# A change to a kernel

A Trainium2 kernel in raw Bass. Each change is traced through the code before it is run; then its result is given, and at the end why.

## The inputs

From the reference program:

~~~python
kernel_name = 'mk_seq_postln_d2_jaxref_r8_00c114'
~~~

The reference program's inputs, by name, type and shape:

~~~text
L0_attn_x: float32 [2, 1024, 256]
L0_attn_in_proj_w: float32 [1160, 256]
L0_attn_conv_w: float32 [640, 4]
L0_attn_conv_b: float32 [640]
L0_attn_dt_bias: float32 [8]
L0_attn_A_log: float32 [8]
L0_attn_D: float32 [8]
L0_attn_norm_w: float32 [512]
L0_attn_out_proj_w: float32 [256, 512]
L0_ffn_w1: float32 [704, 256]
L0_ffn_w2: float32 [704, 256]
L0_ffn_w3: float32 [256, 704]
L1_attn_W_qkv: float32 [256, 8192]
L1_attn_W_z: float32 [256, 4096]
L1_attn_W_b: float32 [256, 32]
L1_attn_W_a: float32 [256, 32]
L1_attn_conv_weight: float32 [8192, 4]
L1_attn_dt_bias: float32 [32]
L1_attn_A_log: float32 [32]
L1_attn_norm_w: float32 [128]
L1_attn_W_out: float32 [4096, 256]
L1_ffn_gate_w: float32 [704, 256]
L1_ffn_up_w: float32 [704, 256]
L1_ffn_down_w: float32 [256, 704]
L1_ffn_gate_s: float32 [704]
L1_ffn_up_s: float32 [704]
L1_ffn_down_s: float32 [256]
~~~

## The kernel

This version passes the check below. Parts that the changes do not touch are left out, as marked.

~~~python
from contextlib import ExitStack, contextmanager
import numpy as np
import concourse.bass as bass
from concourse import mybir
F32 = mybir.dt.float32
BF16 = mybir.dt.bfloat16
F32R = mybir.dt.float32r
ALU = mybir.AluOpType
ACT = mybir.ActivationFunctionType
AX = mybir.AxisListType.X
P = 128
B, L, D = 2, 1024, 256
KT = D // P
N = B * L
W = 512
C = 128
NC = L // C
TAPS = 4
FAR = -30000.0
DI, DS, MH, HD = 512, 64, 8, 64
MIN = 2 * DI + 2 * DS + MH
FF = 704
FT = -(-FF // P)
HK, HV = 16, 32
R = HV // HK
U = NC * R
# ... lines 27 to 31 left out
def stage(nc, *names):
    with ExitStack() as ctx:
        sems = [ctx.enter_context(nc.semaphore(n)) for n in names]
# ... lines 35 to 41 left out
def last(ap, n):
    p, w = ap.shape
    return ap.unsqueeze(2).to_broadcast([p, w, n])
def constants(nc, k, banks):
    with stage(nc, "zeroed", "selected", "blocks_drawn", "below_ready", "below_copied") as (
            block, zeroed, selected, blocks_drawn, below_ready, below_copied):
        @block.gpsimd
        def _(pool):
# ... lines 50 to 59 left out
            pool.memset(k.eps6[:, :], 1e-6).then_inc(zeroed, 1)
# ... lines 61 to 80 left out
            pe.wait_ge(blocks_drawn, 1)
            pe.matmul(banks[0][:, 0:P], k.block_of[:, :], k.block_after[:, :], start=True,
                      stop=True).then_inc(below_ready, 1)
        @block.vector
# ... lines 85 to 90 stand in the diff
        sb = lambda n, s: ctx.enter_context(nc.sbuf_tensor(f"{part}_{n}", s, F32))
        d = sb("ln_d", [P, 3, KT, W])
        sq = sb("ln_sq", [P, 2, KT, W])
        std = sb("ln_std", [P, 2, W])
        inv = sb("ln_inv", [P, W])
        with stage(nc, "mean_ready", "centred", "squared", "var_ready", "std_ready", "inv_ready",
                   "written") as (block, mean_ready, centred, squared, var_ready, std_ready,
                                  inv_ready, written):
            @block.tensor
            def _(pe):
                for g in range(G + 1):
                    if g < G:
# ... lines 103 to 108 left out
                    if g >= 1:
                        v = g - 1
                        pe.wait_ge(squared, v + 1)
                        if v >= 2:
                            pe.wait_ge(std_ready, v - 1)
# ... lines 114 to 118 left out
            def _(act):
                for g in range(G):
# ... lines 121 to 125 left out
                    if g >= 2:
                        act.wait_ge(inv_ready, g - 1)
                    act.activation(std[:, g % 2, :], banks[2 + g % 2][:, :], ACT.Sqrt,
                                   bias=k.eps5[:, :]).then_inc(std_ready, 1)
            @block.vector
            def _(dve):
                for g in range(G + 1):
                    if g < G:
# ... lines 134 to 136 left out
                        dve.tensor_tensor(d[:, g % 3, :, :], r[:, :, g * W:(g + 1) * W],
                                          mid(banks[g % 2][:, :], KT), ALU.subtract).then_inc(centred, 1)
                    if g >= 1:
                        v = g - 1
                        dve.wait_ge(std_ready, v + 1)
                        if v >= 1:
                            dve.wait_ge(written, v)
                        dve.reciprocal(inv[:, :], std[:, v % 2, :]).then_inc(inv_ready, 1)
                        dve.wait_ge(inv_ready, v + 1)
                        dve.tensor_tensor(x[:, :, v * W:(v + 1) * W], d[:, v % 3, :, :],
                                          mid(inv[:, :], KT), ALU.mult).then_inc(written, 1)
def ffn(nc, k, banks, x, r, part, w_up, w_gate, w_down, ternary, scales=None):
    G = N // W
    with ExitStack() as ctx:
        sb = lambda n, s, dt=F32: ctx.enter_context(nc.sbuf_tensor(f"{part}_{n}", s, dt))
# ... lines 152 to 165 left out
        gs, us, ds = (sb("ffn_gs", [P, FT]), sb("ffn_us", [P, FT]), sb("ffn_ds", [P, KT]))
        with stage(nc, "zeroed", "loaded") as (block, zeroed, loaded):
# ... lines 168 to 173 left out
            def _(sp):
                for w, src in zip(whole, (w_gate, w_up)):
                    sp.dma_start(w[:, :, 0:FF], src.rearrange("(k p) f -> p k f", p=P)).then_inc(loaded, 16)
                full = FF // P * P
                wd = whole[2]
                sp.dma_start(wd[:, 0:FT - 1, :],
                             w_down[0:full, :].rearrange("(k p) f -> p k f", p=P)).then_inc(loaded, 16)
                sp.wait_ge(zeroed, 1)
                sp.dma_start(wd[0:FF - full, FT - 1, :], w_down[full:FF, :]).then_inc(loaded, 16)
# ... lines 183 to 188 left out
        if ternary:
# ... lines 190 to 193 left out
            with stage(nc, "sized", "summed", "halved", "rounded", "compared") as (
# ... lines 195 to 206 left out
                def _(dve):
                    dve.wait_ge(summed, 1)
                    dve.tensor_scalar(half[:, 0, :], banks[0][:, 0:3], 0.5 / (FF * D), 0.5e-8,
                                      ALU.mult, ALU.add).then_inc(halved, 1)
                    dve.wait_ge(halved, 1)
                    dve.tensor_scalar(half[:, 1, :], half[:, 0, :], -1.0, None, ALU.mult).then_inc(halved, 1)
                    dve.wait_ge(halved, 2)
                    for i, w in enumerate(whole):
# ... lines 215 to 220 left out
                        dve.tensor_tensor(flat(weights[i]), above[:, :], below[:, :], ALU.subtract).then_inc(rounded, 1)
        with stage(nc, "x_high", "x_split", "products", "gated", "hidden", "h_high", "h_split", "down_ready",
                   "added") as (block, x_high, x_split, products, gated, hidden, h_high, h_split, down_ready, added):
            cols = lambda g: slice(g * W, (g + 1) * W)
# ... lines 225 to 254 left out
            def _(act):
                def take_x(g):
                    if g >= 2:
                        act.wait_ge(products, FT * (g - 1))
                    act.activation(xs[:, g % 2, 0, :, :], x[:, :, cols(g)], ACT.Copy).then_inc(x_high, 1)
                def take_h(s):
# ... lines 261 to 264 left out
                    act.activation(hs[:, g % 2, 0, f, :], h[:, s % 4, :], ACT.Copy).then_inc(h_high, 1)
                if ternary:
                    take_x(0)
                for s in range(G * FT):
# ... lines 269 to 275 left out
                    else:
                        act.activation(sg[:, s % 3, :], src, ACT.Silu, scale=gs[:, f:f + 1]).then_inc(gated, 1)
# ... lines 278 to 284 left out
            def _(pool):
                for s in range(G * FT if ternary else 0):
# ... lines 287 to 290 left out
                    pool.tensor_tensor(hs[:, g % 2, 1, f, :], h[:, s % 4, :], hs[:, g % 2, 0, f, :].bitcast(F32),
                                       ALU.subtract).then_inc(h_split, 1)
            @block.vector
            def _(dve):
                def split_x(g):
                    dve.wait_ge(x_high, g + 1)
                    dve.tensor_tensor(xs[:, g % 2, 1, :, :], x[:, :, cols(g)], xs[:, g % 2, 0, :, :].bitcast(F32),
                                      ALU.subtract).then_inc(x_split, 1)
                if ternary:
                    split_x(0)
                for g in range(G + 1):
                    if g < G:
                        for f in range(FT):
# ... lines 304 to 310 left out
                            if ternary:
                                dve.tensor_tensor(out, sg[:, s % 3, :], up, ALU.mult).then_inc(hidden, 1)
                            else:
                                dve.scalar_tensor_tensor(out=out, in0=up, scalar=us[:, f:f + 1],
                                                         in1=sg[:, s % 3, :], op0=ALU.mult,
                                                         op1=ALU.mult).then_inc(hidden, 1)
                            if ternary and f == 2 and g + 1 < G:
                                split_x(g + 1)
                    if g >= 1:
                        v = g - 1
                        for o in range(KT):
# ... lines 322 to 325 left out
                            else:
                                dve.scalar_tensor_tensor(out=r[:, o, cols(v)], in0=banks[6 + o][:, :],
                                                         scalar=ds[:, o:o + 1], in1=x[:, o, cols(v)],
                                                         op0=ALU.mult, op1=ALU.add).then_inc(added, 1)
def projected_conv(nc, pairs, raw, steps, plain=()):
    S, T = len(steps), len(steps) + len(plain)
    with stage(nc, "product", "evacuated", "tapped", "ready", "chained") as (
# ... lines 333 to 345 left out
        def _(act):
# ... lines 347 to 350 left out
            for s, (w, cols, taps, bias, out) in enumerate(steps):
# ... lines 352 to 359 left out
                else:
                    act.activation(out, src, ACT.Identity, scale=taps[:, TAPS - 1:TAPS],
                                   bias=bias).then_inc(evacuated, 1)
# ... lines 363 to 372 left out
        def _(dve):
            n = 0
            for s, (w, cols, taps, bias, out) in enumerate(steps):
                m = w.shape[2]
                dve.wait_ge(evacuated, s + 1)
                for j in range(TAPS - 1):
                    if j:
                        dve.wait_ge(chained, n)
                    ins = dve.scalar_tensor_tensor(out=out, in0=raw[0:m, s % 2, j:j + L],
# ... lines 382 to 389 left out
def mamba_scalars(nc, k, banks, t, x):
    both = lambda ap: ap.rearrange("p (c b h) -> p c b h", b=B, h=MH)
    bias = t.per_head[:, 0, :].unsqueeze(1).unsqueeze(1).to_broadcast([P, NC, B, MH])
# ... lines 393 to 433 left out
def load_chunk(sp, t, x, i, staged):
    for b in range(B):
        cols = bass.ds(i * C + b * L, C)
# ... lines 437 to 444 left out
def mamba_chunk(nc, k, banks, t, x, i, following):
# ... lines 446 to 448 left out
    with stage(nc, "current", "grams_ready", "spans_ready", "G_ready", "b_ready", "z_ready", "z_gated", "turned",
# ... lines 450 to 468 left out
        def _(pe):
# ... lines 470 to 472 left out
            for b in range(B):
                at = B * C + b * DS
# ... lines 475 to 534 left out
        def _(dve):
# ... lines 536 to 563 left out
            for b in range(B):
                dve.wait_ge(y_step, 2 * B + b + 1)
                dve.wait_ge(z_gated, b + 1)
                dve.tensor_tensor(t.yc[:, b, :], t.yc[:, b, :], t.sz[:, b, :], ALU.mult).then_inc(y_ready, 1)
            for b in range(B):
                dve.tensor_tensor(heads(t.S[:, b, :]), heads(t.S[:, b, :]), last(t.cur[0:DS, b, ALL_M, :], HD),
                                  ALU.mult).then_inc(S_scaled, 1)
# ... lines 571 to 574 left out
            dve.wait_ge(std_ready, 1)
            dve.reciprocal(t.sd[:, 1, :], t.sd[:, 0, :]).then_inc(inv_ready, 1)
            dve.wait_ge(inv_ready, 1)
            for b in range(B):
                dve.tensor_scalar(t.yc[:, b, :], t.yc[:, b, :], t.sd[:, 1, b:b + 1], None, ALU.mult).then_inc(normed, 1)
# ... lines 580 to 584 left out
def mamba(nc, k, banks, pairs, x, r, a):
    with ExitStack() as ctx:
        sb = lambda n, s: ctx.enter_context(nc.sbuf_tensor(n, s, F32))
        w = sb("m_w", [P, KT, MIN])
        wo = sb("m_wo", [P, DI // P, D])
# ... lines 590 to 598 left out
        with stage(nc, "loaded", "decayed") as (block, loaded, decayed):
            @block.sync
            def _(sp):
                sp.dma_start(w[:, :, :], a.in_proj.rearrange("(k p) f -> p k f", p=P)).then_inc(loaded, 16)
                sp.dma_start(wo[:, :, :], a.out_proj.rearrange("(k p) f -> p k f", p=P)).then_inc(loaded, 16)
# ... lines 604 to 621 left out
        for t in range(6):
            m, at = (P, DI + P * t) if t < 4 else (DS, 2 * DI + DS * (t - 4))
# ... lines 624 to 669 left out
def delta_scalars(nc, k, banks, t, a, ctx_sb):
    HH = 2 * HV
    with stage(nc, "projected", "moved", "softened", "soft_done", "log_ready", "sums_ready", "exps_ready",
# ... lines 673 to 687 left out
        def _(dve):
# ... lines 689 to 698 left out
            dve.tensor_tensor(t.g[:, :, :], t.u[:, 2, :, :], mid(t.nega[:, :], NC), ALU.mult).then_inc(log_ready, 1)
# ... lines 700 to 704 left out
        def _(act):
            act.wait_ge(moved, 1)
            act.activation(t.beta[:, :, :], t.beta[:, :, :], ACT.Exp, scale=-1.0).then_inc(beta_exp, 1)
            act.activation(t.u[:, 1, :, :], t.u[:, 0, :, :], ACT.Abs).then_inc(softened, 1)
            act.wait_ge(softened, 1)
            act.activation(t.u[:, 1, :, :], t.u[:, 1, :, :], ACT.Exp, scale=-1.0).then_inc(softened, 1)
            act.wait_ge(softened, 2)
            act.activation(t.u[:, 1, :, :], t.u[:, 1, :, :], ACT.Ln, bias=k.ones[:, 0:1]).then_inc(softened, 1)
# ... lines 713 to 715 left out
BETA, UPTO, AFTER, ALL = range(4)
units = lambda m: m[:, :, :, :].rearrange("p c r l -> p (c r) l")
flat = lambda m, g: units(m)[:, 4 * g:4 * g + 4, :].rearrange("p u l -> p (u l)")
cut = lambda m, c: m[:, c * C:(c + 1) * C]
GR = U // 4
row = lambda m, h: m[bass.ds(h, 1)]
def invert(nc, k, banks, t, a, h, following):
    with stage(nc, "product", "moved", "added", "loaded", "weights_loaded") as (
# ... lines 724 to 728 left out
        mine = {True: [n for n, (s, g) in enumerate(order) if plan[s][3] is not None],
# ... lines 730 to 735 left out
        def _(sp):
            sp.dma_start(t.q2[:, :], t.q[:, :]).then_inc(loaded, 16)
            sp.dma_start(t.wo[:, :, :], row(a.w_out, h).rearrange("o p k f -> p (o k) f")).then_inc(weights_loaded, 16)
# ... lines 739 to 742 left out
        def _(pe):
            for n, (s, g) in enumerate(order):
# ... lines 745 to 757 left out
                mm.then_inc(product, 1)
        @block.scalar
        def _(act):
            for n in mine[False]:
                s, g = order[n]
                act.wait_ge(product, n + 1)
                act.activation(flat(plan[s][2], g), banks[n % 8][:, :], ACT.Copy).then_inc(moved, 1)
        @block.vector
        def _(dve):
            for n in mine[True]:
                s, g = order[n]
                dve.wait_ge(product, n + 1)
# ... lines 770 to 774 left out
            wo = t.wo[:, :, :].rearrange("p r d -> p (r d)")
# ... lines 776 to 779 left out
def evacuate(act, t, s, src, out):
    act.activation(t.raw[:, s % 2, TAPS - 1:], src, ACT.Copy)
    return act.activation(out, src, ACT.Copy, scale=t.taps[:, s, TAPS - 1:TAPS])
def tap(dve, t, s, j, out):
    return dve.scalar_tensor_tensor(out=out, in0=t.raw[:, s % 2, j:j + L], scalar=t.taps[:, s, j:j + 1],
                                    in1=out, op0=ALU.mult, op1=ALU.add)
def scan_and_conv(nc, k, banks, t, h, scan, conv):
    pair = lambda bank: bank[:, 0:R * P]
    grouped = lambda ap: ap.rearrange("p (r l) -> p r l", r=R)
    with stage(nc, "cleared", "new_values", "values_moved", "off_ready", "off_moved", "state_add",
               "state_scaled", "state_ready", "diag_ready", "summed", "gated", "squared",
               "product", "evacuated", "chained", "tapped", "silu_done", "squares_ready", "norms_ready",
               "logd_ready") as (
            block, cleared, new_values, values_moved, off_ready, off_moved, state_add,
            state_scaled, state_ready, diag_ready, summed, gated, squared,
            product, evacuated, chained, tapped, silu_done, squares_ready, norms_ready, logd_ready):
        outs = (t.q[:, :], t.key[:, :], t.v[:, 0, :])
        slot = (1, 0)
        conv_pair = lambda s: t.pairs[2 + s % 2]
# ... lines 799 to 810 stand in the diff
                s, j, kt = i // 4, i // 2 % 2, i % 2
                if i == 8:
                    pe.wait_ge(evacuated, 1)
                mm = pe.matmul(conv_pair(s)[:, j * W:(j + 1) * W], t.w[:, kt, s * P:(s + 1) * P],
                               t.x[:, kt, j * W:(j + 1) * W], start=kt == 0, stop=kt == KT - 1)
                if i % 4 == 3:
                    mm.then_inc(product, 1)
            def norms(s):
                pe.wait_ge(evacuated, 2)
                pe.wait_ge(squares_ready, 2 - s)
                for c in range(NC):
                    at = slot[s] * NC + c
                    mm = pe.matmul(banks[6][:, at:at + 1], cut(t.sq[:, slot[s], :], c), k.ones[:, 0:1],
# ... lines 824 to 866 left out
        def _(act):
            def square(c):
# ... lines 869 to 871 left out
                for r in range(R):
                    ins = act.activation(t.junk[:, r, :], t.y[:, c, r, :], ACT.Square,
                                         accum_out=t.ss[:, c * R + r:c * R + r + 1])
                ins.then_inc(squared, 1)
# ... lines 876 to 881 left out
            for c in range(NC):
                if scan:
# ... lines 884 to 886 left out
                    act.activation(t.Un[:, :, :].rearrange("p r l -> p (r l)"), pair(banks[0]),
                                   ACT.Copy).then_inc(values_moved, 1)
# ... lines 889 to 891 left out
                    for r in range(R):
                        ins = act.activation(t.off[:, r, :], banks[1][:, r * P:(r + 1) * P], ACT.Copy,
                                             scale=t.mine[:, UPTO, c, r:r + 1])
                    ins.then_inc(off_moved, 1)
# ... lines 896 to 899 left out
                if conv and c in (1, 2, 4):
                    s = (1, 2, 4).index(c)
                    act.wait_ge(product, s + 1)
                    evacuate(act, t, s, conv_pair(s), outs[s]).then_inc(evacuated, 1)
# ... lines 904 to 908 left out
        def _(dve):
# ... lines 910 to 914 left out
            for c in range(NC):
                if scan:
# ... lines 917 to 920 left out
                    dve.tensor_tensor(t.S[:, :, :], t.S[:, :, :], last(t.mine[:, ALL, c, :], P),
                                      ALU.mult).then_inc(state_scaled, 1)
# ... lines 923 to 929 left out
                    dve.scalar_tensor_tensor(out=t.y[:, c, :, :].rearrange("p r l -> p (r l)"),
                                             in0=t.y[:, c, :, :].rearrange("p r l -> p (r l)"),
                                             scalar=t.inv[:, 1, c:c + 1], in1=banks[3][:, R * P:2 * R * P],
                                             op0=ALU.mult, op1=ALU.mult).then_inc(gated, 1)
                if conv:
                    for s, j in taps_at[c]:
                        if j == 0:
                            dve.wait_ge(evacuated, s + 1)
                        else:
                            dve.wait_ge(chained, n)
                        ins = tap(dve, t, s, j, outs[s])
                        if j < TAPS - 2:
                            ins.then_inc(chained, 1)
                            n += 1
                        else:
                            ins.then_inc(tapped, 1)
# ... lines 946 to 949 left out
def front_and_tail(nc, k, banks, t, a, h, front, tail):
    with stage(nc, "mine_ready", "roots", "spans_ready", "G_ready", "grams", "E_ready", "P_ready", "TT_cleared",
               "chain", "blocks_out", "blocks_in", "inverse_cleared", "solve_step", "solved", "back_out", "back_in",
               "product", "evacuated", "chained", "tapped", "silu_done", "K_turned", "K_read", "V_turned", "V_read",
               "std_ready", "inv_ready", "normed", "y_turned", "y_moved", "z_ready", "z_moved", "out_ready",
               "added") as (
            block, mine_ready, roots, spans_ready, G_ready, grams, E_ready, P_ready, TT_cleared,
# ... lines 957 to 963 stand in the diff
                pool.memset(t.TT[:, :, :, :], 0.0).then_inc(TT_cleared, 1)
# ... lines 965 to 975 stand in the diff
        def _(sp):
            if front:
                sp.wait_ge(E_ready, NC)
                for r in range(NBL):
                    rows = slice(r * BL, (r + 1) * BL)
                    sp.dma_start(a.scratch[0, :, r, :, :].rearrange("u j i -> j u i"),
                                 units(t.E)[rows, :, rows]).then_inc(blocks_out, 16)
# ... lines 983 to 995 left out
        def _(act):
            if front:
                for j in range(NC // 2):
                    act.wait_ge(spans_ready, j + 1)
# ... lines 1000 to 1013 stand in the diff
                    act.activation(t.yT[:, :, 2 * g * C:2 * (g + 1) * C].rearrange("p r (c l) -> p c r l", l=C),
# ... lines 1015 to 1020 stand in the diff
                        act.activation(t.v[:, 1, :], t.v[:, 1, :], ACT.Silu).then_inc(silu_done, 1)
                    act.wait_ge(z_ready, s + 1)
                    r, j = divmod(s, L // W)
                    act.activation(t.z[:, r, j * W:(j + 1) * W], banks[6 + s % 2][:, :], ACT.Silu).then_inc(z_moved, 1)
        @block.tensor
# ... lines 1026 to 1033 stand in the diff
                    mm = pe.matmul(bank[:, c % 4 * C:(c % 4 + 1) * C], cut(t.key, c), cut(rhs, c), start=True, stop=True)
                mm.then_inc(grams, 1)
            def turn_keys(half):
                for c in range(4):
                    mm = pe.transpose(cut(banks[half], c), cut(t.key, 4 * half + c), k.ident[:, :])
                mm.then_inc(K_turned, 1)
            def v_part(i):
                j, kt = divmod(i, KT)
                mm = pe.matmul(t.pairs[1][:, j * W:(j + 1) * W], t.w[:, kt, 3 * P:4 * P],
                               t.x[:, kt, j * W:(j + 1) * W], start=kt == 0, stop=kt == KT - 1)
                if i == KT * L // W - 1:
                    mm.then_inc(product, 1)
            def z_part(s):
                r, j = divmod(s, L // W)
                if s >= 2:
                    pe.wait_ge(z_moved, s - 1)
                for kt in range(KT):
                    mm = pe.matmul(banks[6 + s % 2][:, :], t.w[:, kt, (4 + r) * P:(5 + r) * P],
                                   t.x[:, kt, j * W:(j + 1) * W], start=kt == 0, stop=kt == KT - 1)
                mm.then_inc(z_ready, 1)
            if front:
# ... lines 1055 to 1059 left out
                span(3)
                gram(0, banks[4], t.q)
                gram(1, banks[5], t.q)
                pe.wait_ge(G_ready, NC // 2)
# ... lines 1064 to 1073 stand in the diff
                for g in range(GR):
                    pe.wait_ge(normed, g + 1)
                    if g >= 2:
                        pe.wait_ge(y_moved, g - 1)
                    for j in range(4):
                        mm = pe.transpose(banks[4 + g % 2][:, j * C:(j + 1) * C], units(t.y)[:, 4 * g + j, :],
# ... lines 1080 to 1105 stand in the diff
            def link(ins):
                nonlocal n
                n += 1
                ins.then_inc(chain, 1)
                dve.wait_ge(chain, n)
            if front:
                dve.reciprocal(t.inv[:, 0, :], t.norm[:, 0, :])
                for j, src in enumerate((t.beta, t.upto_exp, t.after_exp, t.all_exp)):
                    ins = dve.tensor_copy(t.mine[:, j, :, :], src[:, :, bass.ds(R * h, R)])
                ins.then_inc(mine_ready, 1)
                dve.wait_ge(mine_ready, 1)
                link(dve.tensor_tensor(t.sc[:, 0, :, :], t.mine[:, BETA, :, :], last(t.inv[:, 0, :], R), ALU.mult))
                dve.tensor_scalar(t.sc[:, 1, :, :], t.sc[:, 0, :, :], -1.0, None, ALU.mult)
                dve.tensor_tensor(t.sc[:, 2, :, :], t.sc[:, 0, :, :], t.mine[:, AFTER, :, :], ALU.mult)
                link(dve.tensor_scalar(t.sc[:, 3, :, :], t.mine[:, UPTO, :, :], -1.0, None, ALU.mult))
                for c in range(NC):
                    dve.wait_ge(grams, c // 4 + 1)
                    dve.wait_ge(G_ready, c // 2 + 1)
                    for r in range(R):
                        ins = dve.scalar_tensor_tensor(out=t.E[:, c, r, :], in0=cut(banks[2 + c // 4], c % 4),
# ... lines 1126 to 1131 stand in the diff
                        ins = dve.scalar_tensor_tensor(out=t.PT[:, c, r, :], in0=cut(banks[4 + c // 4], c % 4),
                                                       scalar=t.sc[:, 0, c, r:r + 1], in1=t.G[:, c, r, :],
                                                       op0=ALU.mult, op1=ALU.mult)
                ins.then_inc(P_ready, 1)
# ... lines 1136 to 1149 stand in the diff
                    if j:
                        dve.wait_ge(chained, j)
                    tap(dve, t, 3, j, t.v[:, 1, :]).then_inc(chained if j < TAPS - 2 else tapped, 1)
            if tail:
                for s in range(KT * L // W):
# ... lines 1155 to 1167 stand in the diff
    dve.memset(t.inverse[:, 0, :], 0.0).then_inc(cleared, 1)
    dve.wait_ge(cleared, 1)
    dve.memset(t.inverse[:, 0, ::BL + 1], 1.0).then_inc(cleared, 1)
    dve.wait_ge(cleared, 2)
    dve.wait_ge(blocks_in, 16)
    n = 0
    for i in range(1, BL):
        prod = t.prod[:, 0:i * i].rearrange("p (k j) -> p k j", j=i)
        dve.tensor_tensor(prod, tt[:, 0:i, 0:i],
                          ebt[:, 0:i, i:i + 1].rearrange("p j o -> p (o j)").unsqueeze(1).to_broadcast([P, i, i]),
                          ALU.mult).then_inc(solve_step, 1)
# ... lines 1179 to 1185 left out
def delta(nc, k, banks, pairs, x, a):
    t = Names()
    with ExitStack() as ctx:
        sb = lambda n, s: ctx.enter_context(nc.sbuf_tensor("d_" + n, s, F32))
        t.x, t.acc = sb("x", [P, KT, L]), sb("acc", [P, KT, L])
        t.wba, t.heads, t.nega, t.nw = sb("wba", [P, KT, 2 * HV]), sb("heads", [P, 2, HV]), sb("nega", [P, HV]), sb("nw", [P, 1])
        t.beta, t.g, t.upto_exp, t.after_exp, t.all_exp = (
            sb(n, [P, NC, HV]) for n in ("beta", "g", "upto", "after", "all"))
        t.u = sb("u", [P, 3, NC, HV])
        t.w, t.taps, t.wo = sb("w", [P, KT, 6 * P]), sb("taps", [P, 4, TAPS]), sb("wo", [P, R, D])
        t.raw = sb("raw", [P, 2, TAPS - 1 + L])
# ... lines 1197 to 1217 stand in the diff
        with stage(nc, "loaded", "decayed") as (block, loaded, decayed):
            @block.sync
            def _(sp):
                sp.dma_start(t.wba[:, :, :], a.w_ba.rearrange("(k p) f -> p k f", p=P)).then_inc(loaded, 16)
# ... lines 1222 to 1229 left out
            def _(dve):
                dve.memset(t.raw[:, :, 0:TAPS - 1], 0.0)
                dve.wait_ge(decayed, 1)
                dve.tensor_scalar(t.nega[:, :], t.nega[:, :], -1.0, None, ALU.mult)
# ... lines 1234 to 1236 left out
        with nc.Fori(0, B) as b:
            with stage(nc, "copied") as (block, copied):
                @block.vector
                def _(dve):
                    dve.tensor_copy(t.x[:, :, :], x[:, :, bass.ds(b * L, L)]).then_inc(copied, 1)
# ... lines 1242 to 1250 left out
            front_and_tail(nc, k, banks, t, a, 0, front=True, tail=False)
            with nc.Fori(0, HK - 1) as h:
                invert(nc, k, banks, t, a, h, h + 1)
                scan_and_conv(nc, k, banks, t, h + 1, scan=True, conv=True)
                front_and_tail(nc, k, banks, t, a, h + 1, front=True, tail=True)
            invert(nc, k, banks, t, a, HK - 1, None)
            scan_and_conv(nc, k, banks, t, None, scan=True, conv=False)
            front_and_tail(nc, k, banks, t, a, None, front=False, tail=True)
            with stage(nc, "copied") as (block, copied):
                @block.vector
                def _(dve):
                    dve.tensor_copy(x[:, :, bass.ds(b * L, L)], t.acc[:, :, :])
def program(nc, a, parts="mfdg"):
    k = Names()
    with ExitStack() as ctx:
# ... lines 1266 to 1271 stand in the diff
        x = sb("x", [P, KT, N])
        k.psum = ctx.enter_context(nc.psum_tensor("psum", [P, 8, W], F32))
        banks = [k.psum[:, i, :] for i in range(8)]
        pairs = [k.psum[:, 2 * i:2 * i + 2, :].rearrange("p j l -> p (j l)") for i in range(4)]
# ... lines 1276 to 1281 left out
        if "m" in parts:
            with nc.sbuf_tensor("r", [P, KT, N], F32) as r:
                mamba(nc, k, banks, pairs, x, r, a)
                layernorm(nc, k, banks, r, x, "mamba")
        if "f" in parts:
            with nc.sbuf_tensor("r2", [P, KT, N], F32) as r:
# ... lines 1288 to 1292 left out
        if "g" in parts:
            with nc.sbuf_tensor("r3", [P, KT, N], F32) as r:
# ... lines 1295 to 1301 left out
def layout(i):
# ... lines 1303 to 1313 left out
    cols = lambda v, p=P: np.ascontiguousarray(np.resize(v, (-(-len(v) // p), p)).T)
# ... lines 1315 to 1351 left out
~~~

## The check

Each version is built for the chip and then run in the instruction-level simulator with its race detector on. The run must end, and the outputs must be finite and agree with the reference within bounds. A version can fail by a data race, a semaphore race, a deadlock, NaN or inf, wrong values, a read of memory that it has not written, or a refusal by the build. The simulator fills memory that was never written with NaN and refuses most reads of bytes that still belong to an earlier tile.

## Change 1, to the kernel above

~~~diff
--- before.py
+++ after.py
@@ -85,6 +85,7 @@
         def _(dve):
             dve.wait_ge(below_ready, 1)
             dve.tensor_copy(k.later_block[:, :], banks[0][:, 0:P])
+            dve.tensor_copy(k.after_r[:, :], k.after[:, :])
 def layernorm(nc, k, banks, r, x, part):
     G = r.shape[2] // W
     with ExitStack() as ctx:
@@ -799,12 +800,18 @@
         @block.gpsimd
         def _(pool):
             if conv:
-                pool.tensor_copy(t.logd[:, :, :], t.g[:, :, bass.ds(R * h, R)]).then_inc(logd_ready, 1)
+                pool.tensor_copy(t.logd[:, 0, :, :], t.g[:, :, bass.ds(R * h, R)]).then_inc(logd_ready, 1)
                 pool.wait_ge(logd_ready, 1)
+                pool.tensor_copy(t.logd_high[:, :, :], t.logd[:, 0, :, :]).then_inc(logd_ready, 1)
+                pool.wait_ge(logd_ready, 2)
+                high = t.logd_high[:, :, :].bitcast(F32)
+                pool.tensor_tensor(t.logd[:, 1, :, :], t.logd[:, 0, :, :], high, ALU.subtract).then_inc(logd_ready, 1)
+                pool.wait_ge(logd_ready, 3)
                 for c in range(NC):
-                    for r in range(R):
-                        pool.tensor_scalar(t.gU[:, c, r, :], k.upto[:, :], t.logd[:, c, r:r + 1], 1.0,
-                                           ALU.mult, ALU.mult)
+                    for n, part in enumerate((high, t.logd[:, 1, :, :])):
+                        for r in range(R):
+                            pool.tensor_scalar(t.gU[:, n, c, r, :], k.upto[:, :], part[:, c, r:r + 1], 1.0,
+                                               ALU.mult, ALU.mult)
         @block.tensor
         def _(pe):
             def quarter(i):
@@ -957,7 +964,7 @@
             chain, blocks_out, blocks_in, inverse_cleared, solve_step, solved, back_out, back_in,
             product, evacuated, chained, tapped, silu_done, K_turned, K_read, V_turned, V_read,
             std_ready, inv_ready, normed, y_turned, y_moved, z_ready, z_moved, out_ready, added):
-        span_bank = (0, 1, 6, 7)
+        span_bank, out_bank = (0, 1, 6, 7), (4, 5, 2, 3)
         @block.gpsimd
         def _(pool):
             if front:
@@ -965,11 +972,13 @@
                 for c in range(NC):
                     pool.wait_ge(E_ready, c + 1)
                     pool.tensor_tensor(t.LT[:, c, :, :], t.E[:, c, :, :], mid(k.later_block[:, :], R), ALU.mult)
-                for c in range(NC):
-                    if c % 4 == 0:
-                        pool.wait_ge(K_read, c // 4 + 1)
-                    for r in range(R):
-                        for out, j in ((t.eK, 3), (t.Kd, 2)):
+                for out, j in ((t.Kd, 2), (t.eK, 3)):
+                    if j == 3:
+                        pool.wait_ge(P_ready, 1)
+                    for c in range(NC):
+                        if j == 2 and c % 4 == 0:
+                            pool.wait_ge(K_read, c // 4 + 1)
+                        for r in range(R):
                             pool.tensor_scalar(out[:, c, r, :], cut(t.tokens, c), t.sc[:, j, c, r:r + 1], 1.0,
                                                ALU.mult, ALU.mult)
         @block.sync
@@ -1000,14 +1009,17 @@
                     act.activation(t.G[:, 2 * j:2 * j + 2, :, :].rearrange("p c r l -> p (c r l)"),
                                    banks[span_bank[j]][:, :], ACT.Exp).then_inc(G_ready, 1)
                 act.activation(t.root[:, :, :], t.norm[:, :, :], ACT.Sqrt).then_inc(roots, 1)
-            if tail:
-                act.activation(t.std[:, :], t.ss[:, :], ACT.Sqrt, scale=1.0 / P, bias=k.eps6[:, :]).then_inc(std_ready, 1)
-            if front:
                 for half in range(2):
                     act.wait_ge(K_turned, half + 1)
                     act.activation(t.tokens[:, half * W:(half + 1) * W], banks[half][:, :], ACT.Copy).then_inc(K_read, 1)
-                act.wait_ge(product, 1)
-                evacuate(act, t, 3, t.pairs[1], t.v[:, 1, :]).then_inc(evacuated, 1)
+            if tail:
+                act.activation(t.std[:, :], t.ss[:, :], ACT.Sqrt, scale=1.0 / P, bias=k.eps6[:, :]).then_inc(std_ready, 1)
+                act.wait_ge(inv_ready, 1)
+                for g in range(GR):
+                    for u in range(4 * g, 4 * g + 4):
+                        ins = act.activation(units(t.y)[:, u, :], units(t.y)[:, u, :], ACT.Copy,
+                                             scale=t.rstd[:, u:u + 1])
+                    ins.then_inc(normed, 1)
             if tail:
                 for g in range(GR):
                     act.wait_ge(y_turned, g + 1)
@@ -1015,6 +1027,8 @@
                                    banks[4 + g % 2][:, :].rearrange("p (c r l) -> p c r l", r=R, l=C),
                                    ACT.Copy).then_inc(y_moved, 1)
             if front:
+                act.wait_ge(product, 1)
+                evacuate(act, t, 3, t.pairs[1], t.v[:, 1, :]).then_inc(evacuated, 1)
                 for s in range(R * L // W):
                     if s == 2:
                         act.wait_ge(tapped, 1)
@@ -1026,8 +1040,10 @@
         def _(pe):
             def span(j):
                 bank = banks[span_bank[j]]
-                pe.matmul(bank[:, :], k.after[:, :], t.gU[:, 2 * j:2 * j + 2, :, :].rearrange("p c r l -> p (c r l)"),
-                          start=True, stop=False)
+                for n in range(2):
+                    pe.matmul(bank[:, :], k.after_r[:, :],
+                              t.gU[:, n, 2 * j:2 * j + 2, :, :].rearrange("p c r l -> p (c r l)"),
+                              start=n == 0, stop=False)
                 pe.matmul(bank[:, :], k.identb[:, :], k.far[:, :], start=False, stop=True).then_inc(spans_ready, 1)
             def gram(half, bank, rhs):
                 for c in range(half * 4, half * 4 + 4):
@@ -1064,10 +1080,10 @@
                 turn_keys(0)
                 turn_keys(1)
                 z_part(0)
-                z_part(1)
                 pe.wait_ge(E_ready, NC)
                 for i in range(KT * L // W):
                     v_part(i)
+                z_part(1)
             if tail:
                 if front:
                     pe.wait_ge(P_ready, 1)
@@ -1080,26 +1096,27 @@
                                           k.ident[:, :])
                     mm.then_inc(y_turned, 1)
             if tail:
-                if front:
-                    pe.wait_ge(evacuated, 1)
                 pe.wait_ge(y_moved, GR)
                 for s in range(KT * L // W):
                     j, o = divmod(s, KT)
+                    if front and s == 2:
+                        pe.wait_ge(evacuated, 1)
                     for r in range(R):
-                        mm = pe.matmul(banks[2 + s][:, :], t.wo[:, r, o * P:(o + 1) * P],
+                        mm = pe.matmul(banks[out_bank[s]][:, :], t.wo[:, r, o * P:(o + 1) * P],
                                        t.yT[:, r, j * W:(j + 1) * W], start=r == 0, stop=r == R - 1)
                     mm.then_inc(out_ready, 1)
             if front:
                 z_part(2)
-                z_part(3)
                 pe.wait_ge(K_read, 2)
                 pe.wait_ge(silu_done, 1)
-                for c in range(NC):
-                    if c >= 2:
-                        pe.wait_ge(V_read, c - 1)
-                    for r in range(R):
-                        mm = pe.transpose(banks[c % 2][:, r * C:(r + 1) * C], cut(t.v[:, r, :], c), k.ident[:, :])
+                for m in range(NC // 2):
+                    if m >= 2:
+                        pe.wait_ge(V_read, m - 1)
+                    for u in range(2 * R):
+                        mm = pe.transpose(cut(banks[m % 2], u), cut(t.v[:, u % R, :], 2 * m + u // R), k.ident[:, :])
                     mm.then_inc(V_turned, 1)
+                    if m == 1:
+                        z_part(3)
         @block.vector
         def _(dve):
             n = 0
@@ -1126,6 +1143,10 @@
                                                        scalar=t.sc[:, 1, c, r:r + 1], in1=t.G[:, c, r, :],
                                                        op0=ALU.mult, op1=ALU.mult)
                     ins.then_inc(E_ready, 1)
+            if tail:
+                dve.wait_ge(std_ready, 1)
+                dve.reciprocal(t.rstd[:, :], t.std[:, :]).then_inc(inv_ready, 1)
+            if front:
                 for c in range(NC):
                     dve.wait_ge(grams, 3 + c // 4)
                     for r in range(R):
@@ -1136,14 +1157,6 @@
                 dve.wait_ge(roots, 1)
                 link(dve.reciprocal(t.inv[:, 1, :], t.root[:, 1, :]))
                 dve.tensor_scalar(t.inv[:, 1, :], t.inv[:, 1, :], P ** -0.5, None, ALU.mult)
-            if tail:
-                dve.wait_ge(std_ready, 1)
-                dve.reciprocal(t.rstd[:, :], t.std[:, :]).then_inc(inv_ready, 1)
-                dve.wait_ge(inv_ready, 1)
-                for g in range(GR):
-                    dve.tensor_tensor(units(t.y)[:, 4 * g:4 * g + 4, :], units(t.y)[:, 4 * g:4 * g + 4, :],
-                                      last(t.rstd[:, 4 * g:4 * g + 4], P), ALU.mult).then_inc(normed, 1)
-            if front:
                 solve(dve, t, inverse_cleared, blocks_in, solve_step, solved)
                 dve.wait_ge(evacuated, 1)
                 for j in range(TAPS - 1):
@@ -1155,13 +1168,16 @@
                     j, o = divmod(s, KT)
                     dve.wait_ge(out_ready, s + 1)
                     cols = slice(j * W, (j + 1) * W)
-                    dve.tensor_tensor(t.acc[:, o, cols], t.acc[:, o, cols], banks[2 + s][:, :],
+                    dve.tensor_tensor(t.acc[:, o, cols], t.acc[:, o, cols], banks[out_bank[s]][:, :],
                                       ALU.add).then_inc(added, 1)
             if front:
                 for c in range(NC):
-                    dve.wait_ge(V_turned, c + 1)
-                    dve.tensor_scalar(t.V[:, c, :, :].rearrange("p r l -> p (r l)"), banks[c % 2][:, 0:R * C],
-                                      t.root[:, 0, c:c + 1], None, ALU.mult).then_inc(V_read, 1)
+                    dve.wait_ge(V_turned, c // 2 + 1)
+                    at = c % 2 * R * C
+                    ins = dve.tensor_scalar(t.V[:, c, :, :].rearrange("p r l -> p (r l)"),
+                                            banks[c // 2 % 2][:, at:at + R * C], t.root[:, 0, c:c + 1], None, ALU.mult)
+                    if c % 2:
+                        ins.then_inc(V_read, 1)
 def solve(dve, t, cleared, blocks_in, solve_step, solved):
     tt = t.inverse[:, 0, :].rearrange("p (k i) -> p k i", i=BL)
     ebt = t.blk[:, :].rearrange("p (j i) -> p j i", i=BL)
@@ -1197,21 +1213,21 @@
         t.q, t.q2, t.key = sb("q", [P, L]), sb("q2", [P, L]), sb("k", [P, L])
         t.pairs, t.ident = pairs, k.ident
         t.v, t.z = sb("v", [P, R, L]), sb("z", [P, R, L])
-        t.mine, t.sc, t.logd = sb("mine", [P, 4, NC, R]), sb("sc", [P, 4, NC, R]), sb("logd", [P, NC, R])
+        t.mine, t.sc, t.logd = sb("mine", [P, 4, NC, R]), sb("sc", [P, 4, NC, R]), sb("logd", [P, 2, NC, R])
+        t.gU = ctx.enter_context(nc.sbuf_tensor("d_gU", [P, 2, NC, R, C], F32R))
+        t.logd_high = ctx.enter_context(nc.sbuf_tensor("d_logd_high", [P, NC, R], F32R))
         t.norm, t.inv, t.root = (sb(n, [P, 2, NC]) for n in ("norm", "inv", "root"))
         full = lambda n: sb(n, [P, NC, R, C])
         t.E, t.G, t.LT, t.PT = full("E"), full("G"), full("LT"), full("PT")
         t.inverses = sb("inverses", [P, 2, U, C])
         t.TT, t.T = (t.inverses[:, m, :, :].rearrange("p (c r) l -> p c r l", r=R) for m in range(2))
-        t.eK, t.Kd, t.V = full("eK"), full("Kd"), full("V")
+        t.Kd, t.V = full("Kd"), full("V")
         t.ZT, t.Z2, t.ZT2 = full("ZT"), full("Z2"), full("ZT2")
-        t.Z, t.Z4 = t.E, t.G
-        t.WT = full("WT")
+        t.Z, t.eK, t.Z4, t.WT = t.E, t.G, t.ZT, t.LT
         t.blk, t.inverse, t.prod = sb("blk", [P, BL * BL]), sb("inverse", [P, 2, BL * BL]), sb("prod", [P, BL * BL])
         t.S, t.Un, t.off, t.junk = (sb(n, [P, 2, P]) for n in ("S", "Un", "off", "junk"))
         t.ss, t.std, t.rstd = (sb(n, [P, U]) for n in ("ss", "std", "rstd"))
         t.sq = t.ZT[:, :, :, :].rearrange("p c r l -> p (c r l)").rearrange("p (s l) -> p s l", s=2)
-        t.gU = t.eK
         t.tokens = t.ZT[:, 0:NC // 2, :, :].rearrange("p c r l -> p (c r l)")
         t.y, t.yT = t.Z2, t.ZT2[:, :, :, :].rearrange("p c r l -> p (c r l)").rearrange("p (r l) -> p r l", r=R)
         assert U * NBL == P
@@ -1266,6 +1282,7 @@
         sb = lambda n, s, dt=F32: ctx.enter_context(nc.sbuf_tensor(n, s, dt))
         k.ident, k.identb, k.ones, k.mean_of = sb("ident", [P, P]), sb("identb", [P, P], BF16), sb("ones", [P, P]), sb("mean_of", [P, P])
         k.upto, k.after, k.later_block = sb("upto", [P, P]), sb("after", [P, P]), sb("later_block", [P, P])
+        k.after_r = sb("after_r", [P, P], F32R)
         k.far = sb("far", [P, 4 * P], BF16)
         k.block_of, k.block_after = sb("block_of", [NBL, P]), sb("block_after", [NBL, P])
         k.eps5, k.eps6 = sb("eps5", [P, 1]), sb("eps6", [P, 1])
~~~

### Trace

1. The diff, hunk by hunk.
 - `constants`: DVE also copies `k.after` to `k.after_r` (new, F32R [P,P]).
 - `scan_and_conv` pool: `t.logd` gains a part axis; `t.logd_high` and the remainder are made with `logd_ready` 1 to 3; `t.gU` gains axis n.
 - `front_and_tail`: `out_bank` (4,5,2,3). Pool writes all `Kd` first, then `eK` after `P_ready`.
 - ACT: K_read copies move before std; y is scaled on ACT with `normed`; `evacuate` moves after `y_moved`.
 - PE: `span` has two F32R matmuls plus the bf16 one; z_part(1) follows v_part; the `evacuated` wait is at s == 2; V transposes come two chunks per bank; z_part(3) comes after m == 1.
 - DVE: the reciprocal sits between the E and PT loops, the old scaling is gone, and V reads are repaired to match.
 - Buffers: eK on G, Z4 on ZT, WT on LT; gU has its own 16 KiB.

2. `k.after_r` source. DVE runs `dve.wait_ge(below_ready, 1)`, then both copies. `below_ready` comes from a PE matmul behind `pe.wait_ge(blocks_drawn, 1)`. Is `k.after` written before `blocks_drawn`? The pool lines that select it are left out, so this order cannot be confirmed. The semaphore names suggest selections first and blocks last. The destination is allocated in `program`, and the first reader is `span`, many stages later.

3. Log-decay split. The pool copies logd part 0 (inc 1, wait 1), copies into `logd_high` (inc 2, wait 2), then subtracts the bitcast high into part 1 (inc 3, wait 3). Each read on this engine has a semaphore wait between it and its producer, and every increment is by the pool itself, so no wait can be met by another. Scalars `part[:, c, r:r+1]` are [P,1] F32: one is a bitcast view, the other is plain. The gU output is F32R, in0 is `k.upto` F32. At c=0, n=0, r=0 it writes gU[:,0,0,0,:]; last is gU[:,1,7,1,:]. All 2·8·2 slices are written.

4. Matmuls in `span`. For j=3, `t.gU[:, n, 6:8, :, :]` flattens to 2·2·128 = 512 columns, one bank. Both operands are F32R, and both buffers are written through F32R views, as `hs` in `ffn` is. Flags: n=0 start=True, n=1 start=False, then the bf16 far term with stop=True. The PSUM page says first_mm clears the bank's `has_written` bits and later ones add, so the sum is high + low + far. Products with a 0/1 `after` matrix keep high exact; low loses only its own tail. Precision stays near fp32.

5. Is gU overwritten while still read? The pool writes it in the scan stage, PE reads it in the front stage. It no longer shares with eK.

6. eK on G. Writers of G: ACT Exp, closed by `G_ready`. Readers: DVE E loop and DVE PT loop, the last PT instruction carrying `P_ready`. The pool has `if j == 3: pool.wait_ge(P_ready, 1)` before its first eK write. DVE is strict FIFO, so earlier PT reads are finished too. The Kd loop waits `K_read` 1 at c=0 and 2 at c=4, so tokens are complete before eK's pass. That pass has its tokens in ZT, and no printed line of this stage writes ZT otherwise. sc[:,3] precedes E through `link`.

7. Z4 on ZT and WT on LT. Does `invert` still read ZT when it writes Z4, or LT when it writes WT? Its `plan` and `order` are left out, so the printed lines neither close nor open this. Outside `invert`, LT is next written by the front stage's pool after the scan has ended, and `t.sq` on ZT is scan's. This is a residual risk.

8. Cycle check with front and tail. ACT: G, roots, then `K_turned` 1, 2. PE: turn_keys follow `G_ready` 4, so they arrive. ACT does std (std_ready). DVE, after the E loop, waits std_ready, then reciprocal gives inv_ready. E needs only `grams` and `G_ready`. ACT waits inv_ready 1, scales four units per g, `normed` 1 to 4. PE: z_part(0), `E_ready` 8, v_part, z_part(1), `P_ready`, then `normed` g+1. DVE reaches P_ready with no wait of its own on PE beyond grams 4; std_ready also needs `K_turned` 2, which PE raises before its `E_ready` and `P_ready` waits. PE transposes g=0,1; g=2 waits y_moved 1; g=3 waits 2. ACT copies y_turned 1 to 4. No cycle so far.

9. Next, PE waits y_moved 4, s=0 and 1 write banks 4 and 5; s=2 waits `evacuated` 1. ACT, after y_moved 4, waits `product` 1 (already raised by v_part) and evacuates. DVE in `solve` waits on DMAs begun after E_ready, then evacuated, then taps. ACT z: s=0, 1 have z_ready 1, 2; s=2 waits `tapped`. PE z_part(2) needs z_moved 1, then `silu_done`, which comes from ACT right after tapped. All advance.

10. V loop. m=0 bank 0, m=1 bank 1, then z_part(3) needs z_moved 2, already given. ACT's z_ready 3 was raised by z_part(2). m=2 waits V_read 1, m=3 waits 2. DVE: c=0, 1 wait V_turned 1, read bank 0 at 0 and 256; c=1 increments V_read to 1. c=7 waits V_turned 4, reads bank 1 at 256. Transpose u=3 of m=0 lands at 384:512, head 1, chunk 1; DVE at c=1 reads 256:512 as (r l). The layouts agree. For m=2, bank 0 is rewritten only after chunk 1 was read.

11. PSUM sharing. Banks 2,3: E reads end at `E_ready` 8 before v_part; ACT reads end at `evacuated` before s=2. Banks 4,5: PT reads end at P_ready; ACT's yT reads end at y_moved 4 before s=0. DVE reads 4 while PE fills 5, then 2, 3: different banks. Bank 6: z_part(2) behind z_moved 1. Bank 7: z_part(1) starts after `G_ready` 4. Banks 0,1: K_read 2.

12. ACT scaling: Copy with scale `t.rstd[:, u:u+1]` is the form `evacuate` already uses. rstd is guarded by inv_ready, and y goes to PE by `normed`. The removed DVE wait guarded only the removed multiplies. With front=False, std, inv_ready and normed all still run; no P_ready or evacuated wait is taken.

13. Space. Growth: gU +16384, eK and WT −16384, logd +64, logd_high +64, after_r +512, so +640 bytes.
 - Delta: the early tensors x to raw are 41948; q, q2, k 12288; v, z 16384; mine, sc, logd, logd_high, norms 896; gU 16384; E, G, LT, PT 32768; inverses 16384; Kd, V 16384; ZT, Z2, ZT2 24576; blk, inverse, prod 4096; S group 4096; ss group 192. Sum 186396.
 - Outer: x 16384, constants about 5896. Total 208676 against about 208 KiB.
 
 Some 4300 bytes remain; alignment adds about 100. Lines left out in `program` could hold more, but the growth is small.

14. Weighing. Every printed hand-off closes. The riskiest new access is the pool's eK write over G, closed by `pool.wait_ge(P_ready, 1)`. What remains open is unseen: the `invert` order under the new aliases and the place of `k.after` before `blocks_drawn`. A race would be the likeliest failure there. The forecast is a pass.

Verdict before the run: it passes the check (chance of passing: 79 in 100).

### Result

The version passed the check.

## Why change 1 passed

A near version was refused by the build:

~~~text
AssertionError: ran out of SBUF while allocating tensor d_S (dt.float32[128, 2, 128]); need 1024B, have 160B (base=229184, top=229344)
  line 1301, in program: delta(nc, k, banks, pairs, x, a)
  line 1221, in delta: t.S, t.Un, t.off, t.junk = (sb(n, [P, 2, P]) for n in ("S", "Un", "off", "junk"))
  line 1221, in <genexpr>: t.S, t.Un, t.off, t.junk = (sb(n, [P, 2, P]) for n in ("S", "Un", "off", "junk"))
  line 1198, in <lambda>: sb = lambda n, s: ctx.enter_context(nc.sbuf_tensor("d_" + n, s, F32))
~~~

From that version to this one (the hunks that bear on the fault; 8 others are left out):

~~~diff
--- before.py
+++ after.py
@@ -973,9 +973,11 @@
                     pool.wait_ge(E_ready, c + 1)
                     pool.tensor_tensor(t.LT[:, c, :, :], t.E[:, c, :, :], mid(k.later_block[:, :], R), ALU.mult)
-                for c in range(NC):
-                    if c % 4 == 0:
-                        pool.wait_ge(K_read, c // 4 + 1)
-                    for r in range(R):
-                        for out, j in ((t.eK, 3), (t.Kd, 2)):
+                for out, j in ((t.Kd, 2), (t.eK, 3)):
+                    if j == 3:
+                        pool.wait_ge(P_ready, 1)
+                    for c in range(NC):
+                        if j == 2 and c % 4 == 0:
+                            pool.wait_ge(K_read, c // 4 + 1)
+                        for r in range(R):
                             pool.tensor_scalar(out[:, c, r, :], cut(t.tokens, c), t.sc[:, j, c, r:r + 1], 1.0,
                                                ALU.mult, ALU.mult)
@@ -1215,7 +1222,7 @@
         t.inverses = sb("inverses", [P, 2, U, C])
         t.TT, t.T = (t.inverses[:, m, :, :].rearrange("p (c r) l -> p c r l", r=R) for m in range(2))
-        t.eK, t.Kd, t.V = full("eK"), full("Kd"), full("V")
+        t.Kd, t.V = full("Kd"), full("V")
         t.ZT, t.Z2, t.ZT2 = full("ZT"), full("Z2"), full("ZT2")
-        t.Z, t.Z4, t.WT = t.E, t.G, t.LT
+        t.Z, t.eK, t.Z4, t.WT = t.E, t.G, t.ZT, t.LT
         t.blk, t.inverse, t.prod = sb("blk", [P, BL * BL]), sb("inverse", [P, 2, BL * BL]), sb("prod", [P, BL * BL])
         t.S, t.Un, t.off, t.junk = (sb(n, [P, 2, P]) for n in ("S", "Un", "off", "junk"))
~~~

The tightest place is SBUF. `full` takes 8·2·128·4 = 8192 bytes per partition. The change gives `d_gU` its own 16384 bytes. The near version already had `WT` on `LT`, but kept `full("eK")`. Its message puts the base at 229184 before `d_S`, with 160 bytes left where 1024 are needed.

This version drops that tensor: `t.Kd, t.V = full("Kd"), full("V")`. The base there becomes 220992. `S`, `Un`, `off` and `junk` take 4096 and the `ss` group takes 192, which ends at 225280 and leaves 4064 below the 229344 top. The rule is the allocator's, as the message states it.

The alias `t.eK = t.G` then needs an order. The vector engine reads `t.G` in the E and PT loops. The gpsimd writes `eK` only after `pool.wait_ge(P_ready, 1)`, and `P_ready` is on the last PT instruction. Splitting the gpsimd loop into all of `Kd`, then all of `eK`, lets `Kd` go ahead without that wait. `Z4` had been on `G` and moves to `ZT`; its uses in `invert` are left out, and only the pass speaks for them. The near build stopped at allocation, so it shows nothing about these orders. The build and simulator pass; a chip is not run.

The trace in hindsight. The forecast was right. Steps 6 and 13 decide it: the order on `G`, and the space. Step 13's 186396 and 208676 recount correctly, but "Some 4300 bytes remain; alignment adds about 100" is off. From the message's base, less 8192, 4288 more bytes are placed, and 4064 remain.

Step 2 guessed at left-out lines for `k.after` before `blocks_drawn`, and step 7 left the `invert` order under `Z4` and `WT` open. The pass settles both for the simulator. It also settles the space doubt about left-out lines in `program`. The other printed counts, in steps 8 to 11, hold.

To carry over. When a change adds a large buffer and pays for it by aliasing another, add the space in bytes, then find the last reader of the shared tensor and the wait that holds the new writer behind it.
